# A change to a kernel

A Trainium2 kernel in raw Bass. Each change is traced through the code before it is run; then its result is given, and at the end why.

## The inputs

From the reference program:

~~~python
kernel_name = 'mk_audio_tower_d2_tok_audfeat512_r4_ba1c73'
~~~

The reference program's inputs, by name, type and shape:

~~~text
x: float32 [32, 750, 64]
L0_tok_W: float32 [1024, 128]
L0_tok_b: float32 [128]
L0_tok_gamma: float32 [128]
L0_tok_beta: float32 [128]
L0_attn_A_log: float32 [128, 16]
L0_attn_ln_gamma: float32 [128]
L0_attn_ln_beta: float32 [128]
L0_attn_delta_W: float32 [128, 1]
L0_attn_delta_b: float32 [1]
L0_attn_B_W: float32 [128, 2048]
L0_attn_B_b: float32 [2048]
L0_attn_C_W: float32 [128, 2048]
L0_attn_C_b: float32 [2048]
L0_attn_D_W: float32 [128, 128]
L0_attn_D_b: float32 [128]
L0_attn_D_scale: float32 [128]
L0_attn_key_W: float32 [128, 64]
L0_attn_key_b: float32 [64]
L0_attn_recall_W: float32 [64, 128]
L0_attn_recall_b: float32 [128]
L0_attn_gate_W: float32 [128, 1]
L0_attn_gate_b: float32 [1]
L0_attn_M: float32 [64, 64]
L0_ffn_w_gating: float32 [128, 6]
L0_ffn_gamma: float32 [128]
L0_ffn_w1: float32 [6, 128, 512]
L0_ffn_w2: float32 [6, 512, 128]
L1_attn_qkv_w: float32 [384, 128]
L1_attn_qkv_b: float32 [384]
L1_attn_rpb: float32 [16, 13]
L1_attn_proj_w: float32 [128, 128]
L1_attn_proj_b: float32 [128]
L1_ffn_router_w: float32 [11, 128]
L1_ffn_W1: float32 [6, 128, 341]
L1_ffn_b1: float32 [6, 341]
L1_ffn_W2: float32 [6, 341, 128]
L1_ffn_b2: float32 [6, 128]
~~~

## The kernel

This version passes the check below. Parts that the changes do not touch are left out, as marked.

~~~python
import math
from contextlib import ExitStack
import concourse.bass as bass
from concourse import mybir
def audio_tower(nc, t, out):
    f32 = mybir.dt.float32
    f32r = mybir.dt.float32r
    ALU = mybir.AluOpType
    ACT = mybir.ActivationFunctionType
    AX = mybir.AxisListType.X
    B, L, D = out.shape
    CB = 4
    NCH = B // CB
    NP = NCH // 2
    CT = CB * L
    TOK = B * L
    G = L + 1
    NS = 16
    NE = 6
    HID = 512
    HT = HID // D
    FF = 341
    FT = 3
    FR = FF - 2 * D
    K = 7
    HEADS = 16
    OH = K * HEADS
    NPART = 11
    LG0 = 400
    TS = 128
    NTILE = (TOK + NE * (TS - 1)) // TS
    NTILE += NTILE % 2
    NTHR = -(-TOK // TS)
    SCALE = float(D // HEADS) ** -0.5
    EPS = 1e-5
    HB = 2
    NH = NCH // HB
# ... lines 38 to 45 left out
    with ctx:
        def sb(name, shape, dt=f32):
            return ctx.enter_context(nc.sbuf_tensor("s_" + name, shape, dt))
        def sem(name):
            return ctx.enter_context(nc.semaphore(name))
        xfm = sb("xfm", [128, TOK])
        xnfm = sb("xnfm", [128, TOK])
        H = sb("H", [L, B, D])
# ... lines 54 to 59 left out
        MR = sb("MR", [64, 128])
# ... lines 61 to 78 left out
        A_c = sb("A_c", [128, NS])
        gate = sb("gate", [L, B])
        slot = sb("slot", [L, B], mybir.dt.uint32)
        R_COLS = 10 * TOK + 1
        R = sb("R", [128, R_COLS])
        psum = ctx.enter_context(nc.psum_tensor("psum", [128, 8, 512], f32))
        XD = D + 4
        RX = TOK + TS
        EMPTY = NE // 2 * RX
        XROWS = EMPTY + (NTILE - TOK // TS) * TS
        x_sorted = nc.dram_tensor("x_sorted", (XROWS, XD), f32, kind="Internal").ap()
        y_rows = nc.dram_tensor("y_rows", (TOK + XROWS, D), f32, kind="Internal").ap()
        taken = [0]
        def fresh():
            taken[0] = 0
        def take(*shape, parts=128):
            n = 1
            for s in shape:
                n *= s
            view = R[0:parts, taken[0]:taken[0] + n]
            taken[0] += n
            assert taken[0] <= R_COLS
            if len(shape) > 1:
                ax = "abcd"[:len(shape)]
                view = view.rearrange("p (" + " ".join(ax) + ") -> p " + " ".join(ax),
                                      **{x: s for x, s in zip(ax, shape)})
            return view
        def bank(b, parts=128, n=CT):
            return psum[0:parts, b, 0:n]
        def bank_tm(b):
            return psum[0:L, b, 0:CB * D].rearrange("p (j d) -> p j d", j=CB)
# ... lines 110 to 117 left out
        N_PREP = 9 * 16
        def wait_apart(eng, s, value):
            eng.wait_ge(s, value)
            if not isinstance(value, int):
                eng.sem_inc(apart, 1)
        class Tally:
            def __init__(self, eng, s):
                self.eng, self.sem, self.base, self.n = eng, s, 0, 0
            def add(self, ins):
                self.n += 1
                return ins.then_inc(self.sem, 1)
            def wait(self, apart=False):
                (wait_apart(self.eng, self.sem, self.base + self.n) if apart
                 else self.eng.wait_ge(self.sem, self.base + self.n))
            def loop(self, trips, per):
                start = self.base + self.n
                with self.eng.Fori(0, trips) as i:
                    self.base, self.n = start + i * per, 0
                    yield i
                    assert self.n == per, (self.n, per)
                self.base, self.n = start + trips * per, 0
        def stage_end(eng, k):
            eng.drain().then_inc(stage_done, 1)
            eng.wait_ge(stage_done, 4 * (k - 1))
        def fm(tile, c):
            return tile[:, bass.ds(c * CT, CT)]
        def seqs(tile, c):
            return tile[:, bass.ds(c * CB, CB), :]
        def col(name, k=0):
            return cols[:, at[name] + k:at[name] + k + 1]
        class Norm:
            def __init__(self, tag, n):
                self.n = n
                self.var_ready = sem(tag + "_var_ready")
                self.rstd_ready = sem(tag + "_rstd_ready")
                self.xs_ready = sem(tag + "_xs_ready")
                self.xs1_ready = sem(tag + "_xs1_ready")
                self.xT_ready = sem(tag + "_xT_ready")
                self.xT_free = sem(tag + "_xT_free")
        def norm_stats(dve, nm, step, src, u, two=False):
# ... lines 158 to 173 left out
        def norm_pool(pool, nm, step, u, c, ready, two):
            if two:
                wait_apart(pool, nm.xs1_ready, c + 1)
                last = pool.tensor_tensor(rs2[:, u], pa2[:, u], mhalf2[:, :, :], ALU.pow)
            else:
                step.add(pool.tensor_scalar(pa[:, u, :], mv[:, u, :, 1], 1.0, EPS, ALU.mult, ALU.add))
                step.wait()
                last = pool.tensor_tensor(rstd[:, u, :], pa[:, u, :], mhalf, ALU.pow)
            last.then_inc(ready, 1)
        def norm_apply(dve, nm, u, c, two=False):
            dve.wait_ge(nm.xT_ready, nm.n * (c + 1))
            if two:
                dve.wait_ge(nm.xs1_ready, c + 1)
            for j in range(CB):
                ins = dve.tensor_scalar(xs[:, u, j, :], H[:, bass.ds(c * CB + j, 1), :].rearrange("p a d -> p (a d)"),
                                        mv[:, u, j, 0:1], rstd[:, u, j:j + 1], ALU.subtract, ALU.mult)
            ins.then_inc(nm.xs_ready, 1)
        def norm_second(act, nm, u, c, keep=None):
            wait_apart(act, nm.xs_ready, c + 1)
            if keep is None:
                wait_apart(act, nm.xT_ready, nm.n * (c + 1))
            for j in range(CB):
                dst = xs1[:, u, j, :]
                if keep is not None:
                    dst = keep[:, bass.ds(c * CB + j, 1), :].rearrange("p a d -> p (a d)")
                ins = act.activation(dst, xs[:, u, j, :], ACT.Identity, scale=rstd2[:, u, j:j + 1], bias=0.0)
            ins.then_inc(nm.xs1_ready, 1)
        def norm_transposes(pe, nm, u, c, banks):
            for w in range(nm.n):
                if w:
                    pe.wait_ge(nm.xs1_ready, c + 3)
                else:
                    pe.wait_ge(nm.xs_ready, c + 1)
                pe.wait_ge(nm.xT_free, nm.n * c + w + 1)
                b = banks[w if nm.n == 2 else u]
                for j in range(CB):
                    ins = pe.transpose(psum[:, b, j * L:(j + 1) * L], (xs1 if w else xs)[:, u, j, :], ident[0:L, 0:L])
                ins.then_inc(nm.xT_ready, 1)
        def norm_copies(act, nm, u, c, banks, scale=None, bias=None, dst=xfm, hi=None):
            for w in range(nm.n):
                wait_apart(act, nm.xT_ready, 2 * nm.n + nm.n * c + w + 1)
                b = banks[w if nm.n == 2 else u]
                if w == 0:
                    if nm.n == 1 and hi is not None:
                        act.activation(fm(hi, c), bank(b), ACT.Copy)
                    ins = act.activation(dst[:, u] if dst is lgx else fm(dst, c), bank(b), ACT.Copy)
                else:
                    act.activation(fm(hi, c), bank(b), ACT.Identity, scale=scale, bias=bias)
                    ins = act.activation(fm(xnfm, c), bank(b), ACT.Identity, scale=scale, bias=bias)
                ins.then_inc(nm.xT_free, 1)
# ... lines 224 to 241 left out
        fresh()
        bufB = take(2, TOK)
        bufC = take(2, TOK)
        th = take(2, TOK)
        ea = take(TOK)
        ra = take(2, TOK)
        dl = take(1 + TOK)
        wBC = sb("wBC", [128, 2, 2, D])
        NPAIR = NS // 2
        split_hi = sb("split_hi", [128, NE * FF], f32r)
        split_lo = sb("split_lo", [128, NE * FF], f32r)
        w_hi, w_lo = (x[:, 0:8 * D].rearrange("p (s u k d) -> p s u k d", s=2, u=2, k=2) for x in (split_hi, split_lo))
        v1_hi, v1_lo = (x[:, :].rearrange("p (e f) -> p e f", e=NE) for x in (split_hi, split_lo))
        xn_hi = sb("xn_hi", [128, TOK], f32r)
        xn_lo = sb("xn_lo", [128, TOK], f32r)
        w_hi_ready, w_split, x_split = sem("w_hi_ready"), sem("w_split"), sem("x_split")
        part = sb("part", [128, 2, NH])
        mean = sb("mean", [128, 2])
        skip_b = sb("skip_b", [128, 1])
        delta_mm, delta_act, delta_read = sem("delta_mm"), sem("delta_act"), sem("delta_read")
        wBC_ready = sem("wBC_ready")
        bc_mm = sem("bc_mm")
        bc_free = sem("bc_free")
        Y_zero, Y_added = sem("Y_zero"), sem("Y_added")
        th_ready, ea_ready, ra_ready = sem("th_ready"), sem("ea_ready"), sem("ra_ready")
        th_free, ea_free, ra_free = sem("th_free"), sem("ea_free"), sem("ra_free")
        B_free = sem("B_free")
        prod_ready = sem("prod_ready")
        skip_mm = sem("skip_mm")
        fresh()
        Y = xnfm
        sig = take(2, CT)
        cF = take(2, CT)
        lgx = take(2, CT)
        lg = take(B, NE, parts=L)
        nC = Norm("c", 1)
        hm_mm = sem("hm_mm")
        sig_ready = sem("sig_ready")
        hm_free = sem("hm_free")
        cF_ready = sem("cF_ready")
        cT_ready = sem("cT_ready")
        cT_free = sem("cT_free")
        lg_mm, lg_free = sem("lg_mm"), sem("lg_free")
        BP = 2 * CB
        ex = take(B, NE, parts=L)
# ... lines 287 to 298 left out
        before = take(L, parts=L)
# ... lines 300 to 323 left out
        XN = take(B, XD, parts=L)
# ... lines 325 to 346 left out
        OG = take(B, D, parts=L)
        W_COLS = 3 * D + D + K * OH + K * D + OH + CT + NE * FF + 3 * NE * D + NE + NE + NE * NPART + NE * CB + D
        W_AT = R_COLS - B * D - W_COLS
# ... lines 350 to 412 left out
        FFN = ([(1, e, j) for e in (0, 1, 2) for j in range(FT)]
# ... lines 414 to 417 left out
        NF = len(FFN)
        block = ctx.enter_context(nc.Block())
        @block.sync
        def _(sp):
# ... lines 422 to 434 left out
            sp.dma_start(wBC[:, :, :, :], t["wBC"][0]).then_inc(wBC_ready, 16)
            with sp.Fori(1, NP) as i:
                for u in range(2):
                    sp.wait_ge(y_mm, i * 2 + u + 1)
                    sp.dma_start(xg[:, u], t["xg"][bass.ds(i * 2 + u, 1)].rearrange("a p j n -> (a p) j n"))\
                        .then_inc(xg_ready[u], 16)
            def load_pair(i):
                sp.wait_ge(w_split, i)
                sp.dma_start(wBC[:, :, :, :], t["wBC"][bass.ds(i, 1)].rearrange("a p u k d -> (a p) u k d"))\
                    .then_inc(wBC_ready, 16)
            load_pair(1)
            sp.dma_start(x_sorted.rearrange("(p a) d -> p (a d)", p=128),
                         t["x_init"].rearrange("(p a) d -> p (a d)", p=128)).then_inc(fill_done, 16)
            with sp.Fori(2, NPAIR) as i:
                load_pair(i)
            sp.wait_ge(stage_done, 4)
# ... lines 451 to 464 left out
            sp.wait_ge(scat_done, 16 * B)
            with sp.Fori(0, NTILE // 2) as i:
                for u in range(2):
                    sp.reg_load(x_at[u], tile_x[0:1, bass.ds(i * 2 + u, 1)])
                    sp.wait_ge(id_ready, i * 2 + u + 1)
                    sp.dma_start(xt[:, u], x_sorted[bass.ds(sp.snap(x_at[u], min_val=0, max_val=XROWS - TS), TS)])\
                        .then_inc(xt_ready[u], 16)
            for u in range(2):
                sp.wait_ge(ot_stored[u], 16 * (NTILE // 2))
            for c in range(NCH):
                if c >= 2:
                    sp.wait_ge(og_ready[c % 2], 16 * (c // 2))
                sp.dma_start(seqs(OG, c), y_rows[c * CT:(c + 1) * CT].rearrange("(b l) d -> l b d", l=L))\
                    .then_inc(og_ready[c % 2], 16)
            with sp.Fori(0, NP) as i:
                for u in range(2):
                    sp.wait_ge(out_ready, i * 2 + u + 1)
                    sp.dma_start(out[bass.ds((i * 2 + u) * CB, CB)].rearrange("b l d -> l b d"), fo[:, u])\
                        .then_inc(out_done[u], 16)
            for u in range(2):
                sp.wait_ge(out_done[u], 16 * (NP + 1))
        @block.gpsimd
        def _(pool):
# ... lines 488 to 491 left out
            def rstd_embed(i):
                for u in range(2):
                    wait_apart(pool, nA0[0], i * 2 + u + 1)
                    step.add(pool.tensor_scalar(pa0[:, u, :], mv0[:, u, :, 1], 1.0, EPS, ALU.mult, ALU.add))
                    step.wait()
                    pool.tensor_tensor(rstd0[:, u, :], pa0[:, u, :], mhalf, ALU.pow).then_inc(nA0[1], 1)
            def rstd_stream(i):
                for u in range(2):
                    wait_apart(pool, nA.var_ready, i * 2 + u + 1)
                    norm_pool(pool, nA, step, u, i * 2 + u, nA.rstd_ready, True)
            def split_x(i):
                for u in range(2):
                    c = i * 2 + u
                    wait_apart(pool, nA.xT_free, 2 + 2 * c + 2)
                    pool.tensor_tensor(fm(xn_lo, c), fm(xnfm, c), fm(xn_hi, c).bitcast(f32), ALU.subtract)\
                        .then_inc(x_split, 1)
            before_0 = step.n
            rstd_embed(0)
            rstd_stream(0)
            for i in step.loop(NP - 1, step.n - before_0):
                rstd_embed(i + 1)
                rstd_stream(i + 1)
                split_x(i)
            split_x(NP - 1)
            pool.wait_ge(x_split, NCH)
            pool.wait_ge(delta_mm, NCH)
            pool.memset(Y[:, :], 0.0).then_inc(Y_zero, 1)
            pool.wait_ge(Y_zero, 1)
            def add_state(n, u):
                wait_apart(pool, prod_ready, n + 1)
                pool.dma_start(Y[:, :], bufC[:, u], accum_op=ALU.add, max_dma_last_dim=TOK // 2 * 4)\
                    .then_inc(Y_added, 16)
                pool.wait_ge(Y_added, 16 * n + 16)
            with pool.Fori(0, NPAIR - 1) as i:
                for u in range(2):
                    add_state(i * 2 + u, u)
            stage_end(pool, 2)
            def rstd_c(c):
                pool.wait_ge(nC.var_ready, c + 1)
                norm_pool(pool, nC, step, c % 2, c, nC.rstd_ready, True)
            def scatter(i, lo, hi):
                for b in range(i * BP + lo, i * BP + hi):
                    pool.indirect_dma_start(x_sorted, bass.IndirectOffsetOnAxis(ap=slot[:, b:b + 1], axis=0),
                                            XN[:, b, :], None).then_inc(scat_done, 16)
            pool.wait_ge(rt_const, 9 * 16)
            pool.tensor_copy(XN[:, :, D:XD], token).then_inc(token_ready, 1)
            pool.wait_ge(token_ready, 1)
            pool.wait_ge(fill_done, 16)
            for c in range(4):
                rstd_c(c)
            for i in range(NP):
                pool.wait_ge(nC.xs1_ready, 2 + 2 * i + 2)
                pool.wait_ge(slot_ready, i + 1)
                if i < NP - 2:
# ... lines 546 to 553 left out
            for n in range(NTILE):
                pool.wait_ge(id_ready, 2 + n + 1)
                pool.wait_ge(ot_ready, n + 3)
                pool.indirect_dma_start(y_rows, bass.IndirectOffsetOnAxis(ap=ids[:, n:n + 1], axis=0),
                                        ot[:, n % 2], None).then_inc(ot_stored[n % 2], 16)
            for u in range(2):
                pool.wait_ge(ot_stored[u], 16 * (NTILE // 2))
            stage_end(pool, 4)
            def rstd_e(c, u):
                wait_apart(pool, nE.var_ready, c + 1)
                norm_pool(pool, nE, step, u, c, nE.rstd_ready, False)
            def add_experts(f, lo, hi, first_wait=None):
                for layer, e, j in FFN[lo:hi]:
                    if (layer, j) == (2, FT - 1):
                        if e == 0 and first_wait is not None:
                            wait_apart(pool, fT_ready, first_wait)
                        wait_apart(pool, fo_free, f * NE + e + 3)
                        if e:
                            wait_apart(pool, facc_add, f * NE + e + 2)
                        a3, t3 = (x.rearrange("p (j l) -> p j l", j=CB) for x in (facc, ftmp[:, e % 2]))
                        other = bb.rearrange("p (j o) -> p j o", o=1).to_broadcast([D, CB, L]) if e == 0 else a3
                        pool.tensor_tensor(a3, t3, other, ALU.add).then_inc(facc_add, 1)
# ... lines 576 to 611 left out
        def _(act):
            act.preload_act_table_set("natural_log_exp_and_others")
            act.wait_ge(cols_ready, 16)
            act.activation(A_pos[:, :], cols[:, at["A_log"]:at["A_log"] + NS], ACT.Exp).then_inc(prep_act, 1)
            act.sem_inc(y_fm_ready, 2)
            act.sem_inc(nA.xT_free, 2)
            def load_table(func, k):
                act.activation(unused[:, k:k + 1], ident[:, 0:1], func)
            def bias_copy(i):
                for u in range(2):
                    act.wait_ge(y_mm, i * 2 + u + 3)
                    act.wait_ge(yT_ready, i * 2 + u + 1)
                    act.activation(y_fm[:, u], bank(u), ACT.Identity, bias=col("tok_b"), scale=1.0)\
                        .then_inc(y_fm_ready, 1)
            def normed_twice(i):
                for u in range(2):
                    norm_second(act, nA, u, i * 2 + u)
            def norms_fm(i):
                for u in range(2):
                    norm_copies(act, nA, u, i * 2 + u, (4, 5), col("ln_gamma"), col("ln_beta"), hi=xn_hi)
            def softplus(i):
                for u in range(2):
                    c = i * 2 + u
                    d = dl[:, 1 + c * CT:1 + c * CT + CT]
                    act.wait_ge(delta_read, 2 + c + 1)
                    act.activation(d, d, ACT.Exp).then_inc(delta_act, 1)
                    act.wait_ge(delta_act, 2 * c + 1)
                    act.activation(d, d, ACT.Ln, bias=1.0, scale=1.0).then_inc(delta_act, 1)
            def weights_hi(i, s):
                act.wait_ge(wBC_ready, 16 * i + 16)
                act.activation(w_hi[:, s], wBC[:, :, :, :], ACT.Copy).then_inc(w_hi_ready, 1)
# ... lines 643 to 645 left out
            for i in range(NP):
# ... lines 647 to 651 left out
                norms_fm(i)
            act.sem_inc(bc_free, NH)
            softplus(NP - 1)
            load_table(ACT.Tanh, 0)
            act.wait_ge(delta_act, 2 * NCH)
            def tanh(n, u):
                wait_apart(act, th_free, n + 1)
                act.activation(th[:, u], dl[:, 1:1 + TOK], ACT.Tanh, scale=A_half[:, bass.ds(n, 1)])\
                    .then_inc(th_ready, 1)
            def exp_minus(n):
                wait_apart(act, ea_free, n + 1)
                act.activation(ea, dl[:, 1:1 + TOK], ACT.Exp, scale=A_neg[:, bass.ds(n, 1)])\
                    .then_inc(ea_ready, 1)
            def exp_plus(n, u):
                wait_apart(act, ra_free, n + 1)
                act.activation(ra[:, u], dl[:, 0:TOK], ACT.Exp, scale=A_pos[:, bass.ds(n, 1)])\
                    .then_inc(ra_ready, 1)
            def decays(i):
                tanh(i * 2, 0)
                exp_minus(i * 2)
                exp_plus(i * 2, 0)
                tanh(i * 2 + 1, 1)
                exp_plus(i * 2 + 1, 1)
                exp_minus(i * 2 + 1)
            def group(tile, u, h):
                return tile[:, u, h * HB * CT:(h + 1) * HB * CT].rearrange("p (s n) -> p s n", s=HB)
            def silus(i, us=(0, 1), first=False):
                for u in us:
                    n = i * 2 + u
                    act.wait_ge(B_free, n + 1)
                    for h in range(NH):
                        wait_apart(act, bc_mm, n * 2 * NH + h + 1)
                        act.activation(group(bufB, u, h), psum[:, h * HB:(h + 1) * HB, 0:CT], ACT.Silu,
                                       bias=cols[:, bass.ds(n + at["B_b"], 1)], scale=1.0,
                                       accum_out=part[:, u, h:h + 1]).then_inc(bc_free, 1)
                    if not first:
                        act.wait_ge(Y_added, 16 * n - 16)
                    for h in range(NH):
                        wait_apart(act, bc_mm, n * 2 * NH + NH + h + 1)
                        act.activation(group(bufC, u, h), psum[:, h * HB:(h + 1) * HB, 0:CT], ACT.Silu,
                                       bias=cols[:, bass.ds(n + at["C_b"], 1)], scale=1.0).then_inc(bc_free, 1)
            tanh(0, 0)
            exp_minus(0)
            exp_plus(0, 0)
            silus(0, (0,), True)
            exp_plus(1, 1)
            tanh(1, 1)
            exp_minus(1)
            weights_hi(1, 1)
            silus(0, (1,), True)
            with act.Fori(0, NPAIR // 2 - 1) as i:
                for s in range(2):
                    decays(i * 2 + s + 1)
                    weights_hi(i * 2 + s + 2, s)
                    silus(i * 2 + s + 1)
            decays(NPAIR - 1)
            silus(NPAIR - 1)
            stage_end(act, 2)
            act.sem_inc(nC.xT_free, 2)
            def gates(i):
                for u in range(2):
                    act.wait_ge(hm_mm, i * 2 + u + 1)
                    act.wait_ge(hm_free, i * 2 + u + 1)
                    act.activation(sig[:, u], bank(2 + u), ACT.Sigmoid, bias=col("gate_b"), scale=1.0)\
                        .then_inc(sig_ready, 1)
            def logits_in(i):
                for u in range(2):
                    norm_second(act, nC, u, i * 2 + u, XN[:, :, 0:D])
                for u in range(2):
                    act.wait_ge(lg_mm, i * 2 + u + 1)
                    norm_copies(act, nC, u, i * 2 + u, (6, 7), dst=lgx)
            act.sem_inc(nC.xs1_ready, 2)
            gates(0)
            gates(1)
            with act.Fori(1, NP - 1) as i:
                gates(i + 1)
                logits_in(i - 1)
# ... lines 729 to 736 left out
            def gelu(t, u):
                act.wait_ge(hT_mm, t + 1)
                act.wait_ge(h_mm, t + 3)
                act.activation(hid[:, u], psum[:, 2 + u, 0:HID], ACT.Gelu).then_inc(hid_ready, 1)
            def rows_out(t, u, stored=None):
                if stored is not None:
                    act.wait_ge(ot_stored[u], stored)
                act.wait_ge(o_mm, t + 3)
                act.activation(ot[:, u], psum[:, 6 + u, 0:D], ACT.Copy).then_inc(ot_ready, 1)
            gelu(0, 0)
            gelu(1, 1)
            for u in range(2):
                gelu(2 + u, u)
                rows_out(u, u)
            with act.Fori(2, NTILE // 2) as i:
                for u in range(2):
                    gelu(i * 2 + u, u)
# ... lines 754 to 763 left out
            def gelus(f, lo, hi):
                for layer, e, j in FFN[lo:hi]:
                    if layer == 1:
                        kk = D if j < 2 else FR
                        if j == 0:
                            act.wait_ge(fo_mm, f * NE + e + 1)
                        wait_apart(act, f_mm, (f * NE + e) * FT + j + 1)
                        act.activation(fh[0:kk, e % 3, j], bank(j % 2 if e % 2 == 0 else (j + 1) % 2, kk), ACT.Gelu,
                                       bias=col("b1", 2 * e + j) if j < 2 else b1b[:, e:e + 1], scale=1.0)\
                            .then_inc(f_free, 1)
# ... lines 774 to 813 left out
        def _(dve):
# ... lines 815 to 819 left out
            dve.wait_ge(prep_act, 1)
            step.add(dve.tensor_scalar(A_c[:, :], A_pos[:, :], 1e-4, None, ALU.is_gt))
            step.wait()
            step.add(dve.scalar_tensor_tensor(A_inj[:, :], A_pos[:, :], -1e-12, A_c[:, :], ALU.add, ALU.mult))
            step.wait()
            step.add(dve.tensor_scalar(A_inj[:, :], A_inj[:, :], 1e-12, None, ALU.add))
            step.wait()
            step.add(dve.tensor_scalar(A_half[:, :], A_inj[:, :], 0.5, None, ALU.mult))
            step.add(dve.tensor_scalar(A_neg[:, :], A_inj[:, :], -1.0, None, ALU.mult))
            step.add(dve.reciprocal(A_c[:, :], A_inj[:, :]))
            step.wait()
            step.add(dve.tensor_scalar(A_c[:, :], A_c[:, :], 0.5, None, ALU.mult))
            dve.wait_ge(prep_mm, 1)
            dve.tensor_copy(MR[:, :], psum[0:64, 7, 0:D]).then_inc(prep_cp, 1)
# ... lines 834 to 836 left out
            def row(k):
                return rows[0:L, k:k + 1, :].to_broadcast([L, CB, D])
            def embed_stats(i):
                for u in range(2):
                    dve.wait_ge(yT_ready, i * 2 + u + 3)
                    src = bank_tm(2 + u)
                    for j in range(CB):
                        step.add(dve.bn_stats(stat0[:, u, j, :], src[:, j, :]))
                    step.wait(True)
                    for j in range(CB):
                        ins = dve.bn_aggr(mv0[:, u, j, :], stat0[:, u, j, :])
                    ins.then_inc(nA0[0], 1)
# ... lines 849 to 863 left out
            def stream_norm(i):
                for u in range(2):
                    dve.wait_ge(nA.rstd_ready, i * 2 + u + 1)
                    norm_apply(dve, nA, u, i * 2 + u, True)
            DELTA_CAP = math.log(math.expm1(0.5))
            def weights_lo(i, s):
                dve.wait_ge(w_hi_ready, i + 1)
                dve.tensor_tensor(w_lo[:, s], wBC[:, :, :, :], w_hi[:, s].bitcast(f32), ALU.subtract)\
                    .then_inc(w_split, 1)
            def delta_arg(i):
                for u in range(2):
                    c = i * 2 + u
                    dve.wait_ge(delta_mm, c + 1)
                    dve.tensor_scalar(dl[:, bass.ds(c * CT + 1, CT)], bank(6 + u), col("delta_b"), DELTA_CAP, ALU.add, ALU.min)\
                        .then_inc(delta_read, 1)
            dve.memset(dl[:, 0:1], 0.0)
            before_0 = step.n
            embed_stats(0)
            embed_norm(0)
            before_1 = step.n
            embed_stats(1)
            stream_norm(0)
            embed_norm(1)
            weights_lo(0, 0)
            for i in step.loop(NP - 2, before_1 - before_0):
                embed_stats(i + 2)
                stream_norm(i + 1)
                delta_arg(i)
                embed_norm(i + 2)
            delta_arg(NP - 2)
            stream_norm(NP - 1)
            delta_arg(NP - 1)
            dve.sem_inc(th_free, 2)
            dve.sem_inc(ea_free, 1)
            dve.sem_inc(ra_free, 2)
            dve.sem_inc(B_free, 2)
            def injection(n, u):
                dve.wait_ge(th_ready, n + 1)
                dve.wait_ge(ea_ready, n + 1)
                dve.scalar_tensor_tensor(th[:, u], ea, 1.0, th[:, u], ALU.add, ALU.mult).then_inc(ea_free, 1)
            def decay(n, u):
                dve.wait_ge(ra_ready, n + 1)
                step.add(dve.tensor_scalar(ra[:, u], ra[:, u], 1e6, None, ALU.min))
                step.wait()
                step.add(dve.memset(ra[:, u, 0:TOK:L], 0.0))
            def drive(n, u):
                dve.wait_ge(bc_free, NH + (n * 2 + 1) * NH)
                step.add(dve.reduce_sum(mean[:, u:u + 1], part[:, u, :], axis=AX))
                step.wait()
                step.add(dve.tensor_scalar(mean[:, u:u + 1], mean[:, u:u + 1], 1.0 / TOK, None, ALU.mult))
                step.wait()
                dve.scalar_tensor_tensor(bufB[:, u], bufB[:, u], mean[:, u:u + 1], th[:, u],
                                         ALU.subtract, ALU.mult).then_inc(th_free, 1)
            def recur(n, u):
                dve.wait_ge(th_free, 2 + n + 1)
                dve.tensor_tensor_scan(bufB[:, u], ra[:, u], bufB[:, u], 0.0, ALU.mult, ALU.add).then_inc(ra_free, 1)
            def read_out(n, u):
                dve.wait_ge(ra_free, 2 + n + 1)
                dve.wait_ge(bc_free, NH + (n * 2 + 2) * NH)
                step.add(dve.scalar_tensor_tensor(bufC[:, u], bufB[:, u], A_c[:, bass.ds(n, 1)], bufC[:, u],
                                                  ALU.mult, ALU.mult))
                step.wait()
                dve.sem_inc(B_free, 1)
                dve.sem_inc(prod_ready, 1)
            def pair(i, s, more=True, weights=True):
                n = i * 2
                drive(n, 0)
                recur(n, 0)
                read_out(n, 0)
                if weights:
                    weights_lo(i + 1, s)
                drive(n + 1, 1)
                recur(n + 1, 1)
                if more:
                    injection(n + 2, 0)
                    decay(n + 2, 0)
                read_out(n + 1, 1)
                if more:
                    injection(n + 3, 1)
                    decay(n + 3, 1)
            injection(0, 0)
            decay(0, 0)
            drive(0, 0)
            recur(0, 0)
            read_out(0, 0)
            decay(1, 1)
            injection(1, 1)
            weights_lo(1, 1)
            drive(1, 1)
            recur(1, 1)
            injection(2, 0)
            decay(2, 0)
            read_out(1, 1)
            injection(3, 1)
            decay(3, 1)
            for i in step.loop(NPAIR // 2 - 1, 2 * (2 * 2 + 2 * 3)):
                pair(i * 2 + 1, 0)
                pair(i * 2 + 2, 1)
            pair(NPAIR - 1, 0, False, False)
            dve.wait_ge(Y_added, 16 * (NS - 2))
            for h in range(NH):
                dve.wait_ge(skip_mm, h + 1)
                y3 = Y[:, h * HB * CT:(h + 1) * HB * CT].rearrange("p (s n) -> p s n", s=HB)
                dve.scalar_tensor_tensor(y3, psum[:, h * HB:(h + 1) * HB, 0:CT], skip_b[:, 0:1], y3, ALU.add, ALU.add)
            stage_end(dve, 2)
            dve.sem_inc(hm_free, 2)
            dve.sem_inc(cT_free, 2)
            dve.sem_inc(lg_free, 2)
            def memory_read(i):
                for u in range(2):
                    c = i * 2 + u
                    dve.wait_ge(sig_ready, c + 1)
                    dve.wait_ge(cT_ready, c + 1)
                    step.add(dve.scalar_tensor_tensor(cF[:, u], bank(u), mem_b[:, 0:1], sig[:, u], ALU.add, ALU.mult))
                    step.wait()
                    dve.sem_inc(hm_free, 1)
                    dve.tensor_tensor(cF[:, u], cF[:, u], fm(Y, c), ALU.add).then_inc(cF_ready, 1)
            def onto_stream(i):
                for u in range(2):
                    c = i * 2 + u
                    dve.wait_ge(cT_ready, c + 3)
                    step.add(dve.tensor_tensor(seqs(H, c), bank_tm(4 + u), seqs(H, c), ALU.add))
                    step.wait()
                    dve.sem_inc(cT_free, 1)
                    norm_stats(dve, nC, step, seqs(H, c), u, True)
            def normed(i):
                for u in range(2):
                    dve.wait_ge(nC.rstd_ready, i * 2 + u + 1)
                    norm_apply(dve, nC, u, i * 2 + u, True)
            def by_seq(x, n=BP):
                return x.rearrange("p (b o) -> p b o", o=1).to_broadcast([L, n, NE])
            def by_expert(x):
                return x.rearrange("p (e o) -> p e o", o=1).to_broadcast([L, NE, BP])
            def tt(o, a, b, op):
                step.add(dve.tensor_tensor(o, a, b, op))
                step.wait()
            order = prio[0:L, 0:NE].rearrange("p (o e) -> p o e", o=1)
            def choose(i):
                at8 = bass.ds(i * BP, BP)
                lg8, c8, m1, m3 = lg[:, at8, :], cand[:, at8, :], r1[:, at8], r3[:, at8]
                oh8, cum8 = (x[:, bass.ds(i, 1)].rearrange("p a e k -> p (a e) k") for x in (ohE, cum))
                dve.wait_ge(lg_mm, i * 2 + 4)
                step.add(dve.tensor_copy(lg8.rearrange("p (u j) e -> p u (j e)", u=2),
                                         psum[0:L, 6:8, LG0:LG0 + CB * NE]))
                step.wait()
                dve.sem_inc(lg_free, 2)
                step.add(dve.tensor_reduce(m1, lg8, AX, ALU.max))
                step.wait()
                tt(c8, lg8, by_seq(m1), ALU.is_equal)
                tt(c8, c8, order.to_broadcast([L, BP, NE]), ALU.mult)
                step.add(dve.tensor_reduce(m3, c8, AX, ALU.max))
                step.wait()
                tt(oh8.rearrange("p e k -> p k e"), c8, by_seq(m3), ALU.is_equal)
# ... lines 1017 to 1019 left out
            def place(i):
                cum8 = cum[:, bass.ds(i, 1)].rearrange("p a e k -> p (a e) k")
                dve.wait_ge(cum_ready, i + 1)
                dve.wait_ge(cnt_mm, i + 1)
                dve.tensor_tensor(rank, cum8, by_expert(psum[0:L, 0, LG0:LG0 + NE]), ALU.add).then_inc(cnt_read, 1)
                dve.wait_ge(cnt_read, i + 1)
                step.wait()
                tt(rank, rank, ohS, ALU.mult)
                step.add(dve.tensor_reduce(r2[:, 0:BP], rank.rearrange("p e k -> p k e"), AX, ALU.add))
                step.wait()
                dve.tensor_copy(slot[:, bass.ds(i * BP, BP)], r2[:, 0:BP]).then_inc(slot_ready, 1)
            def per_tile(x, n=NE):
                return x.rearrange("p (o e) -> p o e", o=1).to_broadcast([1, NTILE, n])
# ... lines 1033 to 1047 left out
            onto_stream(2)
            for i in step.loop(NP - 3, step.n - before_1):
                memory_read(i + 3)
                choose(i + 1)
# ... lines 1052 to 1098 left out
            def tile_in(t, u):
                dve.wait_ge(xT_mm, t + 3)
                dve.tensor_copy(ids[:, bass.ds(t, 1)], xt[:, u, D:D + 1]).then_inc(id_ready, 1)
                dve.wait_ge(h_mm, t + 1)
                dve.tensor_scalar(xeT[:, u], psum[:, u, 0:TS], col("ffn_gamma"), None, ALU.mult).then_inc(xeT_ready, 1)
            def hidden_copy(t, u):
                dve.wait_ge(o_mm, t + 1)
                dve.wait_ge(hT_mm, t + 3)
                dve.tensor_copy(hidT[:, u].rearrange("p j t -> p (j t)"), psum[:, 4 + u, 0:HID]).then_inc(hidT_ready, 1)
# ... lines 1108 to 1116 left out
            def first_experts(c, u):
                dve.wait_ge(og_ready[u], 8 * (c - u) + 16)
                g = gate[:, bass.ds(c * CB, CB)].rearrange("p (j o) -> p j o", o=1).to_broadcast([L, CB, D])
                step.add(dve.tensor_tensor(seqs(OG, c), seqs(OG, c), g, ALU.mult))
                step.wait()
                step.add(dve.tensor_tensor(seqs(H, c), seqs(H, c), seqs(OG, c), ALU.add))
                step.wait(True)
                norm_stats(dve, nE, step, seqs(H, c), u)
            def normed_e(c, u):
                dve.wait_ge(nE.rstd_ready, c + 1)
                norm_apply(dve, nE, u, c)
# ... lines 1128 to 1132 left out
            def per_head(x):
                return x.rearrange("p j (h o) -> p j h o", o=1).to_broadcast([L, CB, HEADS, K])
            def windowed(u, o, other, k, op_out):
                q3 = other.rearrange("p (j l) -> p j l", j=CB)
                k3 = qkv[:, u, k].rearrange("p (j l) -> p j l", j=CB)
                o3 = op_out.rearrange("p (j l) -> p j l", j=CB)
                yield o3[:, :, E0:E1], q3[:, :, E0:E1], k3[:, :, o:o + E1 - E0]
                for lo, at_k in ((0, o), (E1, L - K + o)):
                    yield (o3[:, :, lo:lo + E0], q3[:, :, lo:lo + E0],
                           k3[:, :, at_k:at_k + 1].to_broadcast([128, CB, E0]))
            N = slice(0, NPART)
            zz = [z[:, k, N] for k in range(8)]
            s1 = [zs[:, k:k + 1] for k in range(8)]
            def ts(o, a, x, y, p, q=None):
                if q is None:
                    step.add(dve.tensor_scalar(o, a, x, None, p))
                else:
                    step.add(dve.tensor_scalar(o, a, x, y, p, q))
                step.wait()
            def red(o, a, op):
                step.add(dve.tensor_reduce(o, a, AX, op))
                step.wait()
            def first_largest(p, m, one):
                red(m, p, ALU.max)
                step.add(dve.scalar_tensor_tensor(zz[7], p, m, prio[0:CB, N], ALU.is_equal, ALU.mult))
                step.wait()
                red(s1[7], zz[7], ALU.max)
                ts(one, zz[7], s1[7], None, ALU.is_equal)
            def weigh_experts(f, lo, hi):
                for layer, e, j in FFN[lo:hi]:
                    if (layer, j) == (2, FT - 1):
                        dve.wait_ge(facc_add, f * NE + e + 1)
                        dve.wait_ge(fo_mm, f * NE + e + 4)
                        w = ew[:, e].rearrange("p (j o) -> p j o", o=1).to_broadcast([D, CB, L])
                        dve.tensor_tensor(ftmp[:, e % 2].rearrange("p (j l) -> p j l", j=CB),
                                          bank((2, 4)[e % 2]).rearrange("p (j l) -> p j l", j=CB), w, ALU.mult)\
                            .then_inc(fo_free, 1)
            def store_chunk(g, u, turn):
                dve.wait_ge(fT_ready, g + 1)
                dve.wait_ge(out_done[u], 16 * (turn + 1))
                dve.tensor_tensor(fo[:, u], bank_tm(6), seqs(H, g), ALU.add).then_inc(out_ready, 1)
            def dve_chunk(c, u, turn, att=True, ffn=True, out=True, nxt=True):
# ... lines 1175 to 1238 left out
                if ffn:
# ... lines 1240 to 1244 left out
                    step.wait()
                    dve.tensor_reduce(bb, ewb.rearrange("p e b -> p b e"), AX, ALU.add).then_inc(ew_ready, 1)
                    dve.wait_ge(ew_ready, f + 1)
                    weigh_experts(f, 0, 17)
# ... lines 1249 to 1272 left out
                if att:
                    dve.wait_ge(nF.xT_free, c + 3)
                    dve.tensor_tensor(fm(xn_lo, c), fm(xnfm, c), fm(xn_hi, c).bitcast(f32), ALU.subtract)\
                        .then_inc(xf_split, 1)
                    dve.tensor_reduce(srep, fm(xnfm, c).rearrange("p (b l) -> p b l", b=CB), AX, ALU.add)\
                        .then_inc(srep_ready, 1)
            first_experts(0, 0)
# ... lines 1280 to 1289 left out
        def _(pe):
# ... lines 1291 to 1294 left out
            def embed(i):
                for u in range(2):
                    c = i * 2 + u
                    pe.wait_ge(xg_ready[u], 16 * (i + 1))
                    pe.wait_ge(y_fm_ready, c + 1)
                    x4 = xg[:, u].rearrange("p j (b g) -> p j b g", b=CB)
                    for n in range(8):
                        j, h = n // 2, n % 2
                        ins = pe.matmul(bank(u).rearrange("p (b l) -> p b l", b=CB), w_emb[:, j, h, :],
                                        x4[:, j, :, h:h + L], start=(n == 0), stop=(n == 7))
                    ins.then_inc(y_mm, 1)
            def to_tm(i):
                for u in range(2):
                    c = i * 2 + u
                    pe.wait_ge(y_fm_ready, c + 3)
                    pe.wait_ge(yT_free, c + 1)
                    for j in range(CB):
                        ins = pe.transpose(bank_tm(2 + u)[:, j, :], y_fm[:, u, j * L:(j + 1) * L], ident[:, :])
                    ins.then_inc(yT_ready, 1)
            def to_fm(nm, i, banks):
                for u in range(2):
                    norm_transposes(pe, nm, u, i * 2 + u, banks)
            def delta(i):
                for u in range(2):
                    c = i * 2 + u
                    pe.wait_ge(nA.xT_free, 2 + 2 * c + 2)
                    pe.wait_ge(delta_read, c + 1)
                    pe.matmul(bank(6 + u), wprep[:, 1, :], fm(xnfm, c), start=True, stop=True).then_inc(delta_mm, 1)
# ... lines 1323 to 1333 left out
            embed(1)
            with pe.Fori(1, NP - 1) as i:
                to_tm(i)
                embed(i + 1)
# ... lines 1338 to 1343 left out
            delta(NP - 1)
            def states(i, s, first=False):
                for u in range(2):
                    n = i * 2 + u
                    if u == 0:
                        pe.wait_ge(w_split, i + 1)
                    for k in range(2):
                        for h in range(NH):
                            if first and u == 0 and k == 0 and h == NH - 1:
                                pe.wait_ge(delta_read, 2 + NCH)
                            pe.wait_ge(bc_free, n * 2 * NH + k * NH + h + 1)
                            for c in range(h * HB, (h + 1) * HB):
                                a, b = c * CT, (c + 1) * CT
                                pe.matmul(bank(c), w_hi[:, s, u, k, :], xn_lo[:, a:b], start=True, stop=False)
                                pe.matmul(bank(c), w_lo[:, s, u, k, :], xn_hi[:, a:b], start=False, stop=False)
                                ins = pe.matmul(bank(c), w_hi[:, s, u, k, :], xn_hi[:, a:b], start=False, stop=True)
                            ins.then_inc(bc_mm, 1)
            pe.wait_ge(x_split, NCH)
            states(0, 0, True)
            states(1, 1)
            with pe.Fori(1, NPAIR // 2) as i:
                states(i * 2, 0)
                states(i * 2 + 1, 1)
            pe.wait_ge(bc_free, NH + 2 * NH * NS)
            for c in range(NCH):
                pe.matmul(bank(c), w_D[:, :], xfm[:, c * CT:(c + 1) * CT], start=True, stop=False)
            for u in range(2):
                pe.wait_ge(prod_ready, NS - 1 + u)
                for c in range(NCH):
                    ins = pe.matmul(bank(c), ident[:, :], bufC[:, u, c * CT:(c + 1) * CT], start=False, stop=(u == 1))
                    if u == 1 and c % HB == HB - 1:
                        ins.then_inc(skip_mm, 1)
            stage_end(pe, 2)
            pe.sem_inc(cT_ready, 2)
            pe.sem_inc(nC.xT_ready, 2)
            def read_memory(i):
                for u in range(2):
                    c = i * 2 + u
                    pe.wait_ge(hm_free, c + 1)
                    pe.matmul(bank(u), w_mem[:, :], fm(Y, c), start=True, stop=True)
                    pe.matmul(bank(2 + u), wprep[:, 2, :], fm(Y, c), start=True, stop=True).then_inc(hm_mm, 1)
            def memory_tm(i):
                for u in range(2):
                    c = i * 2 + u
                    pe.wait_ge(cF_ready, c + 1)
                    pe.wait_ge(cT_free, c + 1)
                    for j in range(CB):
                        ins = pe.transpose(bank_tm(4 + u)[:, j, :], cF[:, u, j * L:(j + 1) * L], ident[:, :])
                    ins.then_inc(cT_ready, 1)
            def logits(i):
                for u in range(2):
                    c = i * 2 + u
                    pe.wait_ge(nC.xT_free, 2 + c + 1)
                    pe.wait_ge(lg_free, c + 1)
                    for j in range(CB):
                        ins = pe.matmul(psum[0:L, 6 + u, LG0 + j * NE:LG0 + (j + 1) * NE],
                                        lgx[:, u, j * L:(j + 1) * L], smallw[:, 0:NE], start=True, stop=True)
                    ins.then_inc(lg_mm, 1)
# ... lines 1402 to 1405 left out
            def counts(i, total=False):
                n = psum[0:L, 0, LG0:LG0 + NE]
                if not total:
                    pe.wait_ge(cum_ready, i + 1)
                if i:
                    pe.wait_ge(cnt_read, i)
                pe.matmul(n, ones, first_n, start=True, stop=False)
                for k in range(i):
                    ins = pe.matmul(n, ones, cum[:, k, :, BP - 1], start=False, stop=(total and k == i - 1))
                if not total:
                    ins = pe.matmul(n, before, cum[:, i, :, BP - 1], start=False, stop=True)
                ins.then_inc(cnt_mm, 1)
# ... lines 1418 to 1434 left out
            def tile_in(t, u):
                pe.wait_ge(xt_ready[u], 8 * (t - u) + 16)
                pe.transpose(psum[:, u, 0:TS], xt[:, u, 0:D], ident[:, :]).then_inc(xT_mm, 1)
            e_new = [pe.alloc_register("e_new0"), pe.alloc_register("e_new1")]
            e_old = [pe.alloc_register("e_old0"), pe.alloc_register("e_old1")]
            def next_expert(t, u, keep=True):
                if keep:
                    pe.reg_mov(e_old[u], e_new[u])
                pe.reg_load(e_new[u], tile_e[0:1, bass.ds(t, 1)])
            def expert(reg):
                return pe.snap(reg, min_val=0, max_val=NE - 1)
            def layer1(t, u, e):
                pe.wait_ge(xeT_ready, t + 1)
                pe.wait_ge(hid_ready, t + 1)
                pe.matmul(psum[:, 2 + u, 0:HID], xeT[:, u], w1[:, bass.ds(e, 1), :].rearrange("p a h -> p (a h)"),
                          start=True, stop=True).then_inc(h_mm, 1)
            def turn(t, u):
                pe.wait_ge(hid_ready, t + 3)
                for j in range(HT):
                    ins = pe.transpose(psum[:, 4 + u, j * TS:(j + 1) * TS], hid[:, u, j * D:(j + 1) * D], ident[:, :])
                ins.then_inc(hT_mm, 1)
            def layer2(t, u, e):
                pe.wait_ge(hidT_ready, t + 1)
                pe.wait_ge(ot_ready, t + 1)
                for j in range(HT):
                    ins = pe.matmul(psum[:, 6 + u, 0:D], hidT[:, u, j], w2[:, bass.ds(e, 1), j].rearrange("p a d -> p (a d)"),
                                    start=(j == 0), stop=(j == HT - 1))
                ins.then_inc(o_mm, 1)
# ... lines 1463 to 1465 left out
            def moe_step(t, u, more=True):
                layer1(t, u, expert(e_new[u]))
                if more:
                    next_expert(t + 1, 1 - u)
                    tile_in(t + 1, 1 - u)
                turn(t - 1, 1 - u)
                layer2(t - 2, u, expert(e_old[u]))
# ... lines 1473 to 1515 left out
            def result_tm(g):
                pe.wait_ge(facc_add, g * NE + NE + 2)
                for j in range(CB):
                    ins = pe.transpose(bank_tm(6)[:, j, :], facc[:, j * L:(j + 1) * L], ident[:, :])
                ins.then_inc(fT_ready, 1)
# ... lines 1521 to 1598 left out
def kernel(**inp):
# ... lines 1600 to 1603 left out
    B, S, C = a["x"].shape
    L = (S - 16) // 8 + 1
    G, D, CB, NS, NE, K, HEADS = L + 1, 128, 4, 16, 6, 7, 16
    f = np.float32
    def c_(x):
        return np.ascontiguousarray(x)
# ... lines 1610 to 1634 left out
    TOK = B * L
    NTILE = (TOK + NE * 127) // 128
    NTILE += NTILE % 2
    NTHR = -(-TOK // 128)
    RX = TOK + 128
    spare = NTILE - TOK // 128
    XROWS = NE // 2 * RX + spare * 128
# ... lines 1642 to 1676 left out
    first = np.clip(pos - K // 2, 0, L - K) - pos + K - 1
    t["posc"] = c_(np.tile((first[None] == np.arange(K)[:, None]).astype(f), (1, CB)))
# ... lines 1679 to 1695 left out
    aps = {k: nc.dram_tensor("in_" + k, v.shape, f32, kind="ExternalInput").ap() for k, v in t.items()}
    out = nc.dram_tensor("out_0", (B, L, D), f32, kind="ExternalOutput").ap()
# ... lines 1698 to 1701 left out
~~~

## The check

Each version is built for the chip and then run in the instruction-level simulator with its race detector on. The run must end, and the outputs must be finite and agree with the reference within bounds. A version can fail by a data race, a semaphore race, a deadlock, NaN or inf, wrong values, a read of memory that it has not written, or a refusal by the build. The simulator fills memory that was never written with NaN and refuses most reads of bytes that still belong to an earlier tile.

## Change 1, to the kernel above

~~~diff
--- before.py
+++ after.py
@@ -265,7 +265,7 @@
         Y_zero, Y_added = sem("Y_zero"), sem("Y_added")
         th_ready, ea_ready, ra_ready = sem("th_ready"), sem("ea_ready"), sem("ra_ready")
         th_free, ea_free, ra_free = sem("th_free"), sem("ea_free"), sem("ra_free")
-        B_free = sem("B_free")
+        mean_ready = sem("mean_ready")
         prod_ready = sem("prod_ready")
         skip_mm = sem("skip_mm")
         fresh()
@@ -517,14 +517,32 @@
             pool.wait_ge(delta_mm, NCH)
             pool.memset(Y[:, :], 0.0).then_inc(Y_zero, 1)
             pool.wait_ge(Y_zero, 1)
-            def add_state(n, u):
-                wait_apart(pool, prod_ready, n + 1)
+            def add_state(n, u, first=False):
+                wait_apart(pool, prod_ready, n + 3)
+                if not first:
+                    wait_apart(pool, Y_added, 16 * n)
                 pool.dma_start(Y[:, :], bufC[:, u], accum_op=ALU.add, max_dma_last_dim=TOK // 2 * 4)\
                     .then_inc(Y_added, 16)
-                pool.wait_ge(Y_added, 16 * n + 16)
-            with pool.Fori(0, NPAIR - 1) as i:
-                for u in range(2):
-                    add_state(i * 2 + u, u)
+            def mean_of(n, u):
+                wait_apart(pool, bc_free, NH + (n * 2 + 1) * NH)
+                wait_apart(pool, th_free, n + 1)
+                step.add(pool.tensor_tensor(part[:, u, 0:2], part[:, u, 0:2], part[:, u, 2:4], ALU.add))
+                step.wait()
+                step.add(pool.tensor_tensor(mean[:, u:u + 1], part[:, u, 0:1], part[:, u, 1:2], ALU.add))
+                step.wait(True)
+                pool.tensor_scalar(mean[:, u:u + 1], mean[:, u:u + 1], 1.0 / TOK, 0.0, ALU.mult, ALU.add)\
+                    .then_inc(mean_ready, 1)
+            mean_of(0, 0)
+            mean_of(1, 1)
+            add_state(0, 0, True)
+            add_state(1, 1)
+            for i in step.loop(NPAIR - 2, 2 * 2):
+                for u in range(2):
+                    mean_of(i * 2 + 2 + u, u)
+                for u in range(2):
+                    add_state(i * 2 + 2 + u, u)
+            mean_of(NS - 2, 0)
+            mean_of(NS - 1, 1)
             stage_end(pool, 2)
             def rstd_c(c):
                 pool.wait_ge(nC.var_ready, c + 1)
@@ -678,7 +696,7 @@
             def silus(i, us=(0, 1), first=False):
                 for u in us:
                     n = i * 2 + u
-                    act.wait_ge(B_free, n + 1)
+                    act.wait_ge(prod_ready, n + 1)
                     for h in range(NH):
                         wait_apart(act, bc_mm, n * 2 * NH + h + 1)
                         act.activation(group(bufB, u, h), psum[:, h * HB:(h + 1) * HB, 0:CT], ACT.Silu,
@@ -896,7 +914,7 @@
             dve.sem_inc(th_free, 2)
             dve.sem_inc(ea_free, 1)
             dve.sem_inc(ra_free, 2)
-            dve.sem_inc(B_free, 2)
+            dve.sem_inc(prod_ready, 2)
             def injection(n, u):
                 dve.wait_ge(th_ready, n + 1)
                 dve.wait_ge(ea_ready, n + 1)
@@ -907,31 +925,26 @@
                 step.wait()
                 step.add(dve.memset(ra[:, u, 0:TOK:L], 0.0))
             def drive(n, u):
-                dve.wait_ge(bc_free, NH + (n * 2 + 1) * NH)
-                step.add(dve.reduce_sum(mean[:, u:u + 1], part[:, u, :], axis=AX))
-                step.wait()
-                step.add(dve.tensor_scalar(mean[:, u:u + 1], mean[:, u:u + 1], 1.0 / TOK, None, ALU.mult))
-                step.wait()
+                dve.wait_ge(ea_free, n + 2)
+                dve.wait_ge(mean_ready, n + 1)
                 dve.scalar_tensor_tensor(bufB[:, u], bufB[:, u], mean[:, u:u + 1], th[:, u],
                                          ALU.subtract, ALU.mult).then_inc(th_free, 1)
             def recur(n, u):
+                step.wait()
                 dve.wait_ge(th_free, 2 + n + 1)
                 dve.tensor_tensor_scan(bufB[:, u], ra[:, u], bufB[:, u], 0.0, ALU.mult, ALU.add).then_inc(ra_free, 1)
             def read_out(n, u):
                 dve.wait_ge(ra_free, 2 + n + 1)
                 dve.wait_ge(bc_free, NH + (n * 2 + 2) * NH)
-                step.add(dve.scalar_tensor_tensor(bufC[:, u], bufB[:, u], A_c[:, bass.ds(n, 1)], bufC[:, u],
-                                                  ALU.mult, ALU.mult))
-                step.wait()
-                dve.sem_inc(B_free, 1)
-                dve.sem_inc(prod_ready, 1)
+                dve.scalar_tensor_tensor(bufC[:, u], bufB[:, u], A_c[:, bass.ds(n, 1)], bufC[:, u],
+                                         ALU.mult, ALU.mult).then_inc(prod_ready, 1)
             def pair(i, s, more=True, weights=True):
                 n = i * 2
                 drive(n, 0)
                 recur(n, 0)
-                read_out(n, 0)
                 if weights:
                     weights_lo(i + 1, s)
+                read_out(n, 0)
                 drive(n + 1, 1)
                 recur(n + 1, 1)
                 if more:
@@ -956,7 +969,7 @@
             read_out(1, 1)
             injection(3, 1)
             decay(3, 1)
-            for i in step.loop(NPAIR // 2 - 1, 2 * (2 * 2 + 2 * 3)):
+            for i in step.loop(NPAIR // 2 - 1, 2 * 2 * 2):
                 pair(i * 2 + 1, 0)
                 pair(i * 2 + 2, 1)
             pair(NPAIR - 1, 0, False, False)
@@ -1368,7 +1381,7 @@
             for c in range(NCH):
                 pe.matmul(bank(c), w_D[:, :], xfm[:, c * CT:(c + 1) * CT], start=True, stop=False)
             for u in range(2):
-                pe.wait_ge(prod_ready, NS - 1 + u)
+                pe.wait_ge(prod_ready, NS + 1 + u)
                 for c in range(NCH):
                     ins = pe.matmul(bank(c), ident[:, :], bufC[:, u, c * CT:(c + 1) * CT], start=False, stop=(u == 1))
                     if u == 1 and c % HB == HB - 1:
~~~

### Trace

1. The hunks, in order.
 - Semaphores: `B_free` goes, `mean_ready` comes, so the count stays equal.
 - Pool: `add_state` gets offset `n + 3` on `prod_ready` and waits on `Y_added` before its DMA instead of after. New `mean_of` writes `part` and `mean`. The loop becomes two peeled pairs, a `step.loop`, and two closing means.
 - Activation, `silus`: waits on `prod_ready` instead of `B_free`.
 - Vector: initial 2 goes to `prod_ready`. `drive` loses its reduction and waits on `ea_free` and `mean_ready`. `recur` gains `step.wait()`. `read_out` increments directly. `weights_lo` moves before `read_out`. Loop count becomes 8.
 - Tensor engine: final wait becomes `NS + 1 + u`.

2. Shapes. The states use `bank(c)` for c up to `NCH`, and only `h == NH - 1` waits for the delta read of banks 6 and 7. With `HB = 2` that gives NCH = 8, NH = 4. So `part` is [128, 2, 4], and `part[:, u, 0:2] + part[:, u, 2:4]` covers all four columns. `NS = 16`, `NPAIR = 8`.

3. Are the Pool operands legal? All are fp32 SBUF tensors on 128 partitions. The Trainium skill's PSUM page bars GpSimd from PSUM; none of these operands is there. `tensor_scalar(..., 1.0 / TOK, 0.0, mult, add)` has the two-operation form of `norm_pool`. The value is the sum over TOK, as before, with only the summation order changed.

4. Does `mean_of` read `part` after it is written? Activation first adds 4 to `bc_free`, then 8 per state, four of them for B. B of state n ends at 4 + 8n + 4, which is `NH + (n * 2 + 1) * NH`: 8 for n = 0, 16 for n = 1, 128 for n = 15. All four `accum_out` columns are written by then, since each increment sits on its own activation.

5. Can Pool's chain read its own results too early? The first sum is counted and followed by `step.wait()`, the second by `step.wait(True)`, the third carries `mean_ready`. The GPSIMD page of the Trainium skill warns that consecutive Pool instructions are no barrier between cores; here waits separate each pair anyway.

6. Is `mean[:, u]` overwritten while Vector still reads it? `mean_of(n)` waits `th_free >= n + 1`. The semaphore starts at 2 and gains one at each `drive`, so for n = 2 the value 3 means drive(0) completed; for n = 15, 16 means drive(13) completed. n = 0 and 1 are met by the initial 2. The overwrite is ordered.

7. Is `part[:, u]` overwritten by Activation while Pool reads it? `silus` for n + 2 waits `prod_ready >= n + 3`, which is 2 plus read_outs 0 to n. `read_out(n)` follows `drive(n)`, which waited `mean_ready >= n + 1`, and that increment follows Pool's reads of `part`. The same chain protects `bufB[:, u]`: read_out(n), its last reader, carries the increment.

8. `drive` no longer waits on `bc_free`. Who orders its read of `bufB`? Pool waited for all four B activations before producing `mean_ready`, so Vector inherits the order. `bufB` and `part` come from the same activations. For `th[:, u]`, written in place by `injection(n)`, `ea_free` starts at 1 and reaches n + 2 after injections 0 to n. `drive` waits `ea_free, n + 2`, so the same-engine read hazard named on the Vector page is covered.

9. Removed step waits: what did they also protect? They covered `decay`'s final memset into `ra` before the scan. `recur` now opens with `step.wait()`, which waits for every counted decay step. For n = 0 this is decay(0); in the loop's first trip it covers decays 2 and 3. The scan reads `bufB` after `th_free >= n + 3`, meaning drive(n) completed. `read_out` waits `ra_free >= n + 3`, hence recur(n). Both hold.

10. Counters. Vector: each pair has two decays of two steps, two pairs per trip: 8, equal to `2 * 2 * 2`. Pool: two means of two counted steps: 4, equal to `2 * 2`. Trips on Pool are 6, so means and states 2 to 13; means 14 and 15 follow. States 0 to 13 are added, 14 DMAs, matching Vector's `16 * (NS - 2)`.

11. `add_state` and `Y`. `prod_ready >= n + 3` is read_out(n) done. Before DMA n, `Y_added >= 16 * n`: 16 for n = 1, 208 for n = 13. Only one accumulate is in flight, which the DMA page's warning on accumulating DMAs requires. The first has `Y_zero` behind it. Activation's rewrite of `bufC[:, u]` for n waits `16 * n - 16`, so DMA n - 2 finished; n = 15 gives 224, all 14. The last DMA is not awaited by Pool before `stage_end`, but Vector waits 224 before touching `Y` and reaching its own stage end.

12. `weights_lo` moved up: can it overwrite `w_lo[:, s]` under a matmul? In pair(1), `weights_lo(2, 0)` replaces weights used by states 0 and 1. It follows drive(2), which implies B of state 2 was produced and read, so earlier matmuls finished. It also waits on `w_hi_ready >= 3`, from an activation issued after state 1's silus. No race.

13. Deadlock, with Pool's new order mean 2, mean 3, add 2, add 3? Add(1) needs read_out(1). Vector reaches it after injection(2), fed by decays(1), which needs drives 0 and 1, recurs 0 and 1 and injections up to 2, none behind add(1). Mean 2 needs B2, which needs read_out(0). Mean 3 needs B3, hence C2, hence `Y_added >= 16`, from add(0), already issued. Drive(2), weights_lo(2) and read_out(2) follow; weights_hi(2) precedes silus(1) on Activation. Before read_out(3), Vector needs injection(4), thus decays(2), thus C3, which needs add(1) only. The middle trip repeats this with indices moved by two. At the end, mean 15 needs B15, thus C14, thus add(12); C15 needs add(13), which is issued before mean 14. No cycle.

14. Semaphore race? `prod_ready` is incremented only by Vector: first by 2, then by read_outs in program order. `mean_ready` is only Pool's. Each read_out wait names a fixed prefix of these. Final matmuls: 17 is read_outs 0 to 14, 18 all 16, so `bufC` 0 and 1 are ready. No printed use of `B_free` remains; its absence from omitted lines cannot be checked.

15. No fault was found. The riskiest new access is Vector's read of `bufB` and `mean` in `drive` through Pool's signal; `dve.wait_ge(mean_ready, n + 1)` closes it, with `pool` waiting on `bc_free` beforehand. Remaining risk is a builder limit on Pool's extra register-valued waits, and unseen lines. The forecast is a pass.

Verdict before the run: it passes the check (chance of passing: 86 in 100).

### Result

The version passed the check. It also gave the right result on a Trainium2 chip.

## Why change 1 passed

A near version failed with a data race:

~~~text
RaceCondition: Single-core race (core 0)
READ(s_R) without proper synchronization with prior op WRITE(s_R) which is DVE instruction #271, but this READ is only synchronized with DVE instructions through #269.
Prior Instruction I-2976 : DVE TensorScalarPtr wait:S[ea_ready]>=2 out=[dt.float32@s_R_set+14720:[[29441, 128], [1, 2944]]] in=[dt.float32@s_R_set+17664:[[29441, 128], [1, 2944]], 1, dt.float32@s_R_set+14720:[[29441, 128], [1, 2944]]] op0=AluOpType.add reverse0=False op1=AluOpType.mult reverse1=False apply_transpose=False is_tensor_scalar_addr=False is_scalar_tensor_tensor=True is_tensor_tensor_scan=False negate_second_output=False  update:S[ea_free]++1
[cut]
~~~

From that version to this one:

~~~diff
--- before.py
+++ after.py
@@ -926,8 +926,10 @@
                 step.add(dve.memset(ra[:, u, 0:TOK:L], 0.0))
             def drive(n, u):
+                dve.wait_ge(ea_free, n + 2)
                 dve.wait_ge(mean_ready, n + 1)
                 dve.scalar_tensor_tensor(bufB[:, u], bufB[:, u], mean[:, u:u + 1], th[:, u],
                                          ALU.subtract, ALU.mult).then_inc(th_free, 1)
             def recur(n, u):
+                step.wait()
                 dve.wait_ge(th_free, 2 + n + 1)
                 dve.tensor_tensor_scan(bufB[:, u], ra[:, u], bufB[:, u], 0.0, ALU.mult, ALU.add).then_inc(ra_free, 1)
~~~

Vector's own read-after-write on `th` is where this could most easily break. `injection(n, u)` writes `th[:, u]`, and `drive(n, u)` reads it as its last tensor input. In the kernel before the change, `drive` issued a counted `reduce_sum` and `tensor_scalar` after the injection. Its `step.wait()` calls therefore also ordered that write. The change moves the reduction to Pool and removes those waits.

The near version kept only `mean_ready` there. The message names an injection waiting `ea_ready>=2`, writing at 14720 = 5 × 2944, which is `th[:, 1]`, and reading `ea` at 17664 = 6 × 2944. It is therefore `injection(1, 1)`. The reader is not printed; likely it is `drive(1, 1)`. State 1 is exposed because `decay(1, 1)` comes before `injection(1, 1)`, so the wait inside the decay reaches only #269, not #271.

`dve.wait_ge(ea_free, n + 2)` closes it: 1 initially plus injections 0 to n is n + 2, so 3 for state 1. The rule comes from the message and from the Vector engine page of the Trainium skill: program order and the DRAIN do not make a same-engine read after a write safe. The same hunk's `step.wait()` in `recur` covers the decay's `memset`.

The trace in hindsight. The forecast was right. Step 8 decided it: it asked who orders `th[:, u]` once the reduction leaves `drive`, and closed that with `ea_free` starting at 1 and reaching n + 2, the line the near version lacked. Step 9 asked what the removed step waits had protected and named the `ra` memset, closed by `recur`'s `step.wait()`. Recounted against the code: `bc_free` 8, 16 and 128; loop counts 8 and 4; 14 DMAs; `prod_ready` 17 and 18. The build and simulator run settle step 14's doubt about unseen uses of `B_free` and step 15's about register-valued waits on Pool. Step 15 ranked the `bufB` and `mean` path riskiest; the near run shows that `th` was fragile too.

To carry over. When a reduction moves from one engine to another, list every earlier write that its step waits also ordered on the old engine, including tensors the reduction never touched. Check that the remaining consumer waits on the producer of each one, above all where the issue order of a peeled iteration differs.
